# A change to a kernel

A Trainium2 kernel in Tile for eight cores. Each change is traced through the code before it is run; then its result is given, and at the end why.

## The inputs

From the reference program:

~~~python
kernel_name = 'mk_xattn_seq_d1_seqx_r4_0c7efa'
~~~

The reference program's inputs, by name, type and shape, before any split over the cores:

~~~text
x: bfloat16 [32, 100, 320]
ctx_768: bfloat16 [32, 361, 192]
L0_xattn_n1_g: bfloat16 [320]
L0_xattn_n1_b: bfloat16 [320]
L0_xattn_q1: bfloat16 [320, 320]
L0_xattn_k1: bfloat16 [320, 320]
L0_xattn_v1: bfloat16 [320, 320]
L0_xattn_o1_w: bfloat16 [320, 320]
L0_xattn_o1_b: bfloat16 [320]
L0_xattn_n2_g: bfloat16 [320]
L0_xattn_n2_b: bfloat16 [320]
L0_xattn_q2: bfloat16 [320, 320]
L0_xattn_k2: bfloat16 [192, 320]
L0_xattn_v2: bfloat16 [192, 320]
L0_xattn_o2_w: bfloat16 [320, 320]
L0_xattn_o2_b: bfloat16 [320]
L0_xattn_n3_g: bfloat16 [320]
L0_xattn_n3_b: bfloat16 [320]
L0_xattn_ff_w1: bfloat16 [320, 2560]
L0_xattn_ff_b1: bfloat16 [2560]
L0_xattn_ff_w2: bfloat16 [1280, 320]
L0_xattn_ff_b2: bfloat16 [320]
~~~

## The kernel

This version passes the check below.

~~~python
from contextlib import ExitStack
from concourse import bass, mybir
F32 = mybir.dt.float32
BF16 = mybir.dt.bfloat16
I32 = mybir.dt.int32
ACT = mybir.ActivationFunctionType
ALU = mybir.AluOpType
ENG = mybir.EngineType
B = 4
N = 100
D = 320
DP = 384
H = 20
JP = 366
CTX = 192
EPS = 1e-5
JT = (121, 120, 120)
U_SELF = (
    ((0, ((0, 0), (1, 0))), (1, ((0, 0), (1, 0)))),
    ((2, ((0, 0), (1, 0))), (3, ((0, 0), (1, 0)))),
    ((0, ((2, 0),)), (1, ((2, 0),))),
)
_BL = [(m, t) for m in range(3) for t in range(3)]
U_CROSS = tuple(
    ((ga, tuple(bl[i:i + 2])), (ga + 1, tuple(bl[i:i + 2])))
    for ga, bl in ((0, _BL), (2, _BL[:6])) for i in range(0, len(bl), 2)
)
def input_shard_spec():
    b8 = ("core_a", "core_b", "hbm")
    return {"x": (b8, None, None), "ctx_768": (b8, None, None)}
def kernel(tc, ins, outs):
    nc = tc.nc
    out = outs[0]
    P = "L0_xattn_"
    with ExitStack() as es:
        const = es.enter_context(tc.sbuf_pool(name="const", bufs=1))
        work = es.enter_context(tc.sbuf_pool(name="work", bufs=3))
        ps_s = es.enter_context(tc.psum_pool(name="ps_s", bufs=2))
        ps_o = es.enter_context(tc.psum_pool(name="ps_o", bufs=2))
        ps_m = es.enter_context(tc.psum_pool(name="ps_m", bufs=2))
        es.enter_context(tc.manual_schedule(engines={ENG.Activation}))
        x0 = const.tile([N, B, D], BF16, name="x0")
        xv = ins["x"][:, :, :].rearrange("b n d -> n b d")
        vec = const.tile([32, DP], BF16, name="vec")
        w = {}
        def load_w(eng, key, n=D):
            t = const.tile([128, 3, max(n, DP)], BF16, name="w_" + key)
            src = ins[P + key]
            eng.dma_start(out=t[:, 0:2, 0:n], in_=src[0:256, :].rearrange("(c p) n -> p c n", p=128))
            eng.dma_start(out=t[0:64, 2, 0:n], in_=src[256:320, :])
            w[key] = t
        nc.gpsimd.memset(vec[:, :], 0.0)
        nc.sync.dma_start(out=x0[:, 0:2, :], in_=xv[:, 0:2, :])
        for i, k in enumerate(("n1_g", "n1_b", "n2_g", "n2_b", "n3_g", "n3_b")):
            (nc.sync if i < 2 else nc.gpsimd).dma_start(out=vec[i:i + 1, 0:D], in_=ins[P + k][None, :])
        ctx = const.tile([128, B, 3, CTX], BF16, name="ctx")
        nc.gpsimd.memset(ctx[96:128, :, :, :], 0.0)
        load_w(nc.scalar, "q1")
        load_w(nc.scalar, "k1")
        load_w(nc.scalar, "v1")
        cv = ins["ctx_768"]
        nc.sync.dma_start(
            out=ctx[0:120, 0:2, :, :].rearrange("p b t c -> p b (t c)"),
            in_=cv[0:2, 0:360, :].rearrange("b (p t) c -> p b (t c)", t=3))
        nc.sync.dma_start(out=ctx[120:121, :, 0, :], in_=cv[:, 360:361, :].rearrange("b o c -> o b c"))
        wk2 = const.tile([96, 2, DP], BF16, name="wk2")
        wv2 = const.tile([96, 2, D], BF16, name="wv2")
        nc.sync.dma_start(out=wk2[:, :, 0:D], in_=ins[P + "k2"][:, :].rearrange("(c p) n -> p c n", p=96))
        nc.sync.dma_start(out=wv2[:], in_=ins[P + "v2"][:, :].rearrange("(c p) n -> p c n", p=96))
        nc.sync.dma_start(out=x0[:, 2:4, :], in_=xv[:, 2:4, :])
        load_w(nc.sync, "o1_w")
        load_w(nc.sync, "q2")
        nc.sync.dma_start(
            out=ctx[0:120, 2:4, :, :].rearrange("p b t c -> p b (t c)"),
            in_=cv[2:4, 0:360, :].rearrange("b (p t) c -> p b (t c)", t=3))
        load_w(nc.sync, "o2_w")
        load_w(nc.sync, "ff_w1", 2560)
        w2 = const.tile([128, 10, D], BF16, name="w2")
        nc.sync.dma_start(out=w2[:], in_=ins[P + "ff_w2"][:, :].rearrange("(c p) n -> p c n", p=128))
        b2 = const.tile([N, D], BF16, name="b2")
        ident = const.tile([128, 128], BF16, name="ident")
        nc.vector.memset(ident[:], 0.0)
        nc.gpsimd.affine_select(out=ident[:], in_=ident[:], compare_op=ALU.not_equal, fill=1.0,
                                base=0, pattern=[[-1, 128]], channel_multiplier=1)
        pidx = const.tile([128, 1], I32, name="pidx")
        nc.gpsimd.iota(pidx[:], pattern=[[0, 1]], base=0, channel_multiplier=1)
        par_i = const.tile([128, 1], I32, name="par_i")
        nc.vector.tensor_scalar(par_i[:], pidx[:], 4, 1, op0=ALU.logical_shift_right, op1=ALU.bitwise_and)
        mask = const.tile([128, 2], F32, name="mask")
        nc.vector.tensor_copy(mask[:, 1:2], par_i[:])
        nc.vector.tensor_scalar(mask[:, 0:1], mask[:, 1:2], -1.0, 1.0, op0=ALU.mult, op1=ALU.add)
        mhalf = const.tile([N, 1], F32, name="mhalf")
        nc.vector.memset(mhalf[:], -0.5)
        wk2p = wk2
        nc.gpsimd.memset(wk2p[:, :, D:DP], 0.0)
        for k in ("q1", "k1", "q2"):
            nc.gpsimd.memset(w[k][:, :, D:DP], 0.0)
        for k in ("q1", "k1", "v1"):
            nc.vector.memset(w[k][64:128, 2, :], 0.0)
        zt = [const.tile([N, DP], BF16, name=f"z{i}") for i in range(4)]
        at = [const.tile([N, DP], BF16, name=f"a{i}") for i in range(4)]
        for t in zt + at:
            nc.gpsimd.memset(t[:, D + 1:DP], 0.0)
            nc.gpsimd.memset(t[:, D:D + 1], 1.0)
        for k, bk in (("o1_w", "o1_b"), ("q2", None), ("o2_w", "o2_b"), ("ff_w1", "ff_b1")):
            nc.gpsimd.memset(w[k][64:128, 2, :], 0.0)
            if bk is not None:
                nc.gpsimd.dma_start(out=w[k][64:65, 2, 0:ins[P + bk].shape[0]], in_=ins[P + bk][None, :])
        nc.gpsimd.dma_start(out=b2[:], in_=ins[P + "ff_b2"][None, :].broadcast_to([N, D]))
        z_n = [0, 0]
        v1 = [const.tile([128, H, 17], BF16, name=f"v1_{b}") for b in range(B)]
        v2 = [const.tile([128, 3, H, 17], BF16, name=f"v2_{b}") for b in range(B)]
        pt = [const.tile([128, 2, 432], BF16, name=f"pt{i}") for i in range(4)]
        for t in pt:
            nc.gpsimd.memset(t[:, :, 200:432], 0.0)
        for b in range(B):
            nc.gpsimd.memset(v1[b][:, :, 16:17], 1.0)
            nc.gpsimd.memset(v2[b][:, :, :, 16:17], 1.0)
        pt_n = [0]
        gb = const.tile([128, 3, 8], F32, name="gb")
        pv = ps_m.tile([128, 3, 8], BF16, tag="m", name="pv")
        for m in range(3):
            nc.tensor.transpose(pv[:, m, 0:6], vec[0:6, m * 128:(m + 1) * 128], ident[0:6, 0:6])
        nc.vector.tensor_copy(gb[:, :, 0:6], pv[:, :, 0:6])
        ctxT = [const.tile([96, 2, JP], BF16, name=f"ctxT{b}") for b in range(B)]
        k2T = [const.tile([128, 3, JP], BF16, name=f"k2T{b}") for b in range(B)]
        every = [const.tile([N, 8, D], BF16, name=f"every{b}") for b in range(B)]
        mine = [const.tile([N, D], BF16, name=f"mine{b}") for b in range(B)]
        def per_b(shape, dt, name):
            return [const.tile(shape, dt, name=f"{name}{b}") for b in range(B)]
        hT = [per_b([128, 3, N], BF16, f"h{i}T") for i in range(3)]
        aT = [per_b([128, 3, N], BF16, f"a{i}T") for i in range(2)]
        k1T = per_b([128, 3, N], BF16, "k1T")
        qp = [per_b([128, 3, 2, N], BF16, f"q{i}p") for i in range(2)]
        x1 = per_b([N, D], F32, "x1_")
        x2 = per_b([N, D], F32, "x2_")
        x3 = per_b([N, D], F32, "x3_")
        ffT = per_b([128, 10, N], BF16, "ffT")
        xin = [x0[:, b, :] for b in range(B)]
        def ctx_prep(b, act_v):
            for c in range(2):
                p = ps_m.tile([128, 512], BF16, tag="m", name="pctx")
                for t in range(3):
                    nc.tensor.transpose(p[0:96, t * 122:(t + 1) * 122],
                                        ctx[0:122, b, t, c * 96:(c + 1) * 96], ident[0:122, 0:122])
                nc.vector.tensor_copy(ctxT[b][:, c, :], p[0:96, 0:JP])
            for m in range(3):
                p = ps_m.tile([128, 512], F32, tag="m", name="pk2")
                for c in range(2):
                    nc.tensor.matmul(p[:, 0:JP], wk2[:, c, m * 128:(m + 1) * 128], ctxT[b][:, c, :],
                                     start=c == 0, stop=c == 1)
                nc.vector.tensor_copy(k2T[b][:, m, :], p[:, 0:JP])
            for t in range(3):
                p = ps_m.tile([128, 512], F32, tag="m", name="pv2")
                for c in range(2):
                    nc.tensor.matmul(p[0:122, 0:D], ctxT[b][:, c, t * 122:(t + 1) * 122], wv2[:, c, :],
                                     start=c == 0, stop=c == 1)
                o, i = v2[b][0:122, t, :, 0:16], p[0:122, 0:D].rearrange("p (h d) -> p h d", h=H)
                if act_v:
                    nc.scalar.copy(o, i)
                else:
                    nc.vector.tensor_copy(o, i)
        def ln_T(x, h, li):
            st = work.tile([N, 6], F32, name="st")
            mv = work.tile([N, 2], F32, name="mv")
            nc.vector.bn_stats(st[:], x)
            nc.vector.bn_aggr(mv[:], st[:])
            ve = work.tile([N, 1], F32, name="ve")
            nc.vector.tensor_scalar(ve[:], mv[:, 1:2], EPS, None, op0=ALU.add)
            rs = work.tile([N, 1], F32, name="rs")
            nc.gpsimd.tensor_tensor(rs[:], ve[:], mhalf[:], op=ALU.pow)
            z = zt[z_n[0] % 4]
            z_n[0] += 1
            nc.vector.tensor_scalar(z[:, 0:D], x, mv[:, 0:1], rs[:], op0=ALU.subtract, op1=ALU.mult)
            p = ps_m.tile([128, 3, N], BF16, tag="m", name="pln")
            for m in range(3):
                nc.tensor.transpose(p[:, m, :], z[:, m * 128:(m + 1) * 128], ident[0:N, 0:N])
            nc.vector.tensor_scalar(h[:, 0, :], p[:, 0, :], gb[:, 0, 2 * li:2 * li + 1],
                                    gb[:, 0, 2 * li + 1:2 * li + 2], op0=ALU.mult, op1=ALU.add)
            nc.vector.tensor_scalar(h[:, 1, :], p[:, 1, :], gb[:, 1, 2 * li:2 * li + 1],
                                    gb[:, 1, 2 * li + 1:2 * li + 2], op0=ALU.mult, op1=ALU.add)
            nc.vector.tensor_scalar(h[:, 2, :], p[:, 2, :], gb[:, 2, 2 * li:2 * li + 1],
                                    gb[:, 2, 2 * li + 1:2 * li + 2], op0=ALU.mult, op1=ALU.add)
        def proj_T(wt, h):
            p = ps_m.tile([128, 3, N], F32, tag="m", name="pq")
            for m in range(3):
                for k in range(3):
                    nc.tensor.matmul(p[:, m, :], wt[:, k, m * 128:(m + 1) * 128], h[:, k, :],
                                     start=k == 0, stop=k == 2)
            return p
        def q_evac(p, q):
            nc.vector.tensor_tensor(
                q[:], p[:].unsqueeze(2).broadcast_to([128, 3, 2, N]),
                mask[:].unsqueeze(1).unsqueeze(3).broadcast_to([128, 3, 2, N]), op=ALU.mult)
        def scores(units, kT, vt, q, po):
            first = True
            nj = 122 if units is U_CROSS else N
            for unit in units:
                s = ps_s.tile([128, 2, 512], F32, tag="s", name="s")
                nb = len(unit[0][1])
                for i in range(nb):
                    for t, (g, blocks) in enumerate(unit):
                        m, j = blocks[i]
                        nc.tensor.matmul(
                            s[0:nj, t, i * 200:(i + 1) * 200], kT[32 * g:32 * g + 32, m, j * 122:j * 122 + nj],
                            q[32 * g:32 * g + 32, m, :, :].rearrange("p a n -> p (a n)"),
                            start=True, stop=True, tile_position=(32 * g, 0))
                pe = pt[pt_n[0] % len(pt)]
                pt_n[0] += 1
                nc.scalar.activation(pe[0:nj, :, 0:200 * nb], s[0:nj, :, 0:200 * nb], ACT.Exp, scale=0.25)
                for t, (g, blocks) in enumerate(unit):
                    for i, (m, j) in enumerate(blocks):
                        jn = JT[j] if units is U_CROSS else N
                        for par in range(2):
                            h = 8 * m + 2 * g + par
                            o = i * 200 + par * 100
                            v = vt[0:jn, j, h, :] if units is U_CROSS else vt[0:jn, h, :]
                            nc.tensor.matmul(po[:, h * 17:h * 17 + 17], pe[0:jn, t, o:o + 128], v,
                                             start=first, stop=True, skip_group_check=True)
                            first = False
        def attn_out(po, wo, aTt, res, xout):
            ov = po[0:N, 0:340].rearrange("p (h e) -> p h e", e=17)
            r = work.tile([N, H], F32, name="r")
            nc.vector.reciprocal(r[:], ov[:, :, 16])
            a = at[z_n[1] % 4]
            z_n[1] += 1
            nc.vector.tensor_tensor(a[:, 0:D].rearrange("p (h e) -> p h e", e=16), ov[:, :, 0:16],
                                    r[:].unsqueeze(2).broadcast_to([N, H, 16]), op=ALU.mult)
            p = ps_m.tile([128, 3, N], BF16, tag="m", name="pat")
            for m in range(3):
                nc.tensor.transpose(p[:, m, :], a[:, m * 128:(m + 1) * 128], ident[0:N, 0:N])
            nc.vector.tensor_copy(aTt[:], p[:])
            q = ps_m.tile([128, 512], F32, tag="m", name="po_")
            for k in range(3):
                nc.tensor.matmul(q[0:N, 0:D], aTt[:, k, :], wo[:, k, 0:D], start=k == 0, stop=k == 2)
            nc.vector.tensor_tensor(xout, q[0:N, 0:D], res, op=ALU.add)
        def S1(b):
            h = hT[0][b]
            ln_T(xin[b], h, 0)
            q_evac(proj_T(w["q1"], h), qp[0][b])
            p = proj_T(w["k1"], h)
            nc.vector.tensor_copy(k1T[b][:], p[:])
            p = ps_m.tile([128, 512], F32, tag="m", name="pv1")
            for k in range(3):
                nc.tensor.matmul(p[0:N, 0:D], h[:, k, :], w["v1"][:, k, 0:D], start=k == 0, stop=k == 2)
            nc.scalar.copy(v1[b][0:N, :, 0:16], p[0:N, 0:D].rearrange("p (h d) -> p h d", h=H))
        def A1(b):
            po = ps_o.tile([128, 512], F32, tag="o", name="o")
            scores(U_SELF, k1T[b], v1[b], qp[0][b], po)
            return po
        def O1(b, po):
            attn_out(po, w["o1_w"], aT[0][b], xin[b], x1[b][:])
            ln_T(x1[b][:], hT[1][b], 1)
            q_evac(proj_T(w["q2"], hT[1][b]), qp[1][b])
        def A2(b):
            po = ps_o.tile([128, 512], F32, tag="o", name="o")
            scores(U_CROSS, k2T[b], v2[b], qp[1][b], po)
            return po
        def O2(b, po):
            attn_out(po, w["o2_w"], aT[1][b], x1[b][:], x2[b][:])
            ln_T(x2[b][:], hT[2][b], 2)
            nc.vector.memset(hT[2][b][64:65, 2, :], 1.0)
            nc.gpsimd.tensor_tensor(x3[b][:], x2[b][:], b2[:], op=ALU.add)
        def F(b):
            for half in range(2):
                p = ps_s.tile([128, 2, 512], F32, tag="s", name="pff")
                for ag in (1, 0):
                    for u in range(5):
                        c0 = ag * 1280 + (5 * half + u) * 128
                        for k in range(3):
                            nc.tensor.matmul(p[:, ag, u * N:(u + 1) * N], w["ff_w1"][:, k, c0:c0 + 128], hT[2][b][:, k, :],
                                             start=k == 0, stop=k == 2)
                ge = work.tile([128, 500], BF16, name="ge")
                nc.scalar.activation(ge[:], p[:, 1, 0:500], ACT.Gelu)
                nc.vector.tensor_tensor(ffT[b][:, 5 * half:5 * half + 5, :].rearrange("p u n -> p (u n)"),
                                        p[:, 0, 0:500], ge[:], op=ALU.mult)
            p = ps_m.tile([128, 512], F32, tag="m", name="py")
            for k in range(10):
                nc.tensor.matmul(p[0:N, 0:D], ffT[b][:, k, :], w2[:, k, :], start=k == 0, stop=k == 9)
            nc.vector.tensor_tensor(mine[b][:], p[0:N, 0:D], x3[b][:], op=ALU.add)
        S1(0)
        S1(1)
        oa0 = A1(0)
        oa1 = A1(1)
        O1(0, oa0)
        ctx_prep(0, True)
        O1(1, oa1)
        S1(2)
        ob0 = A2(0)
        ctx_prep(1, False)
        S1(3)
        oa2 = A1(2)
        O2(0, ob0)
        ob1 = A2(1)
        O1(2, oa2)
        oa3 = A1(3)
        ctx_prep(2, False)
        O2(1, ob1)
        ob2 = A2(2)
        O1(3, oa3)
        ctx_prep(3, False)
        F(0)
        F(1)
        ob3 = A2(3)
        O2(2, ob2)
        O2(3, ob3)
        F(2)
        F(3)
        with tc.collective(replica_groups=[list(range(8))], shared_outs=[e[:] for e in every], sems=B) as cc:
            for b in range(B):
                inc = cc.remote_dma_broadcast_einops(
                    every[b][:], mine[b][:], remote_sem=cc.sems[b], repeat="R p f -> S p R f")
                cc.wait_inc(cc.sems[b], inc, acquire=[every[b][:]])
        for b in range(B):
            eng = nc.sync if b % 2 == 0 else nc.scalar
            eng.dma_start(out=out[:, :, :].rearrange("(r b) n d -> b n r d", b=B)[b], in_=every[b][:])
~~~

## The check

Each version is built for the chip and then run in the instruction-level simulator with its race detector on. The run must end, and the outputs must be finite and agree with the reference within bounds. A version can fail by a data race, a semaphore race, a deadlock, NaN or inf, wrong values, a read of memory that it has not written, or a refusal by the build. The simulator fills memory that was never written with NaN and refuses most reads of bytes that still belong to an earlier tile. Tile gives a tile its slot at its first write; tiles of one tag take their slots in the order in which the code first writes them, while other ready work may be reordered; a deadlock over slots is found when the kernel is built.

## Change 1, to the kernel above

~~~diff
--- before.py
+++ after.py
@@ -39,9 +39,23 @@
         ps_o = es.enter_context(tc.psum_pool(name="ps_o", bufs=2))
         ps_m = es.enter_context(tc.psum_pool(name="ps_m", bufs=2))
         es.enter_context(tc.manual_schedule(engines={ENG.Activation}))
+        ident = const.tile([128, 128], BF16, name="ident")
+        nc.vector.memset(ident[:], 0.0)
+        nc.gpsimd.affine_select(out=ident[:], in_=ident[:], compare_op=ALU.not_equal, fill=1.0,
+                                base=0, pattern=[[-1, 128]], channel_multiplier=1)
+        pidx = const.tile([128, 1], I32, name="pidx")
+        nc.gpsimd.iota(pidx[:], pattern=[[0, 1]], base=0, channel_multiplier=1)
+        mhalf = const.tile([N, 1], F32, name="mhalf")
+        nc.vector.memset(mhalf[:], -0.5)
+        zt = const.tile([N, 4, DP], BF16, name="zt")
+        at = const.tile([N, 4, DP], BF16, name="at")
+        nc.vector.memset(zt[:, :, D:DP], 0.0)
+        nc.vector.memset(zt[:, :, D:D + 1], 1.0)
+        z_n = [0, 0]
         x0 = const.tile([N, B, D], BF16, name="x0")
         xv = ins["x"][:, :, :].rearrange("b n d -> n b d")
-        vec = const.tile([32, DP], BF16, name="vec")
+        vec = const.tile([6, DP], BF16, name="vec")
+        nc.vector.memset(vec[:, D:DP], 0.0)
         w = {}
         def load_w(eng, key, n=D):
             t = const.tile([128, 3, max(n, DP)], BF16, name="w_" + key)
@@ -49,79 +63,62 @@
             eng.dma_start(out=t[:, 0:2, 0:n], in_=src[0:256, :].rearrange("(c p) n -> p c n", p=128))
             eng.dma_start(out=t[0:64, 2, 0:n], in_=src[256:320, :])
             w[key] = t
-        nc.gpsimd.memset(vec[:, :], 0.0)
-        nc.sync.dma_start(out=x0[:, 0:2, :], in_=xv[:, 0:2, :])
-        for i, k in enumerate(("n1_g", "n1_b", "n2_g", "n2_b", "n3_g", "n3_b")):
-            (nc.sync if i < 2 else nc.gpsimd).dma_start(out=vec[i:i + 1, 0:D], in_=ins[P + k][None, :])
         ctx = const.tile([128, B, 3, CTX], BF16, name="ctx")
-        nc.gpsimd.memset(ctx[96:128, :, :, :], 0.0)
+        cv = ins["ctx_768"]
+        def load_ctx(b):
+            nc.sync.dma_start(out=ctx[0:120, b, :, :].rearrange("p t c -> p (t c)"),
+                              in_=cv[b, 0:360, :].rearrange("(p t) c -> p (t c)", t=3))
+        nc.sync.dma_start(out=x0[:, 0:1, :], in_=xv[:, 0:1, :])
+        for i, k in enumerate(("n1_g", "n1_b")):
+            nc.gpsimd.dma_start(out=vec[i:i + 1, 0:D], in_=ins[P + k][None, :])
         load_w(nc.scalar, "q1")
-        load_w(nc.scalar, "k1")
-        load_w(nc.scalar, "v1")
-        cv = ins["ctx_768"]
-        nc.sync.dma_start(
-            out=ctx[0:120, 0:2, :, :].rearrange("p b t c -> p b (t c)"),
-            in_=cv[0:2, 0:360, :].rearrange("b (p t) c -> p b (t c)", t=3))
+        nc.sync.dma_start(out=x0[:, 1:2, :], in_=xv[:, 1:2, :])
+        load_ctx(0)
         nc.sync.dma_start(out=ctx[120:121, :, 0, :], in_=cv[:, 360:361, :].rearrange("b o c -> o b c"))
         wk2 = const.tile([96, 2, DP], BF16, name="wk2")
         wv2 = const.tile([96, 2, D], BF16, name="wv2")
+        load_w(nc.scalar, "k1")
+        load_w(nc.scalar, "v1")
         nc.sync.dma_start(out=wk2[:, :, 0:D], in_=ins[P + "k2"][:, :].rearrange("(c p) n -> p c n", p=96))
         nc.sync.dma_start(out=wv2[:], in_=ins[P + "v2"][:, :].rearrange("(c p) n -> p c n", p=96))
         nc.sync.dma_start(out=x0[:, 2:4, :], in_=xv[:, 2:4, :])
+        load_ctx(1)
         load_w(nc.sync, "o1_w")
+        for i, k in enumerate(("n2_g", "n2_b", "n3_g", "n3_b")):
+            nc.sync.dma_start(out=vec[i + 2:i + 3, 0:D], in_=ins[P + k][None, :])
         load_w(nc.sync, "q2")
-        nc.sync.dma_start(
-            out=ctx[0:120, 2:4, :, :].rearrange("p b t c -> p b (t c)"),
-            in_=cv[2:4, 0:360, :].rearrange("b (p t) c -> p b (t c)", t=3))
+        load_ctx(2)
+        load_ctx(3)
         load_w(nc.sync, "o2_w")
         load_w(nc.sync, "ff_w1", 2560)
         w2 = const.tile([128, 10, D], BF16, name="w2")
         nc.sync.dma_start(out=w2[:], in_=ins[P + "ff_w2"][:, :].rearrange("(c p) n -> p c n", p=128))
         b2 = const.tile([N, D], BF16, name="b2")
-        ident = const.tile([128, 128], BF16, name="ident")
-        nc.vector.memset(ident[:], 0.0)
-        nc.gpsimd.affine_select(out=ident[:], in_=ident[:], compare_op=ALU.not_equal, fill=1.0,
-                                base=0, pattern=[[-1, 128]], channel_multiplier=1)
-        pidx = const.tile([128, 1], I32, name="pidx")
-        nc.gpsimd.iota(pidx[:], pattern=[[0, 1]], base=0, channel_multiplier=1)
+        for b in range(B):
+            nc.vector.memset(ctx[96:128, b, 1:3, :], 0.0)
+            nc.vector.memset(ctx[96:128, b, 0, :], 0.0)
+        for k in ("q1", "k1", "v1"):
+            nc.vector.memset(w[k][64:128, 2, :], 0.0)
+        for k in ("q1", "k1"):
+            nc.vector.memset(w[k][:, :, D:DP], 0.0)
+        nc.vector.memset(wk2[:, :, D:DP], 0.0)
         par_i = const.tile([128, 1], I32, name="par_i")
         nc.vector.tensor_scalar(par_i[:], pidx[:], 4, 1, op0=ALU.logical_shift_right, op1=ALU.bitwise_and)
         mask = const.tile([128, 2], F32, name="mask")
         nc.vector.tensor_copy(mask[:, 1:2], par_i[:])
         nc.vector.tensor_scalar(mask[:, 0:1], mask[:, 1:2], -1.0, 1.0, op0=ALU.mult, op1=ALU.add)
-        mhalf = const.tile([N, 1], F32, name="mhalf")
-        nc.vector.memset(mhalf[:], -0.5)
-        wk2p = wk2
-        nc.gpsimd.memset(wk2p[:, :, D:DP], 0.0)
-        for k in ("q1", "k1", "q2"):
-            nc.gpsimd.memset(w[k][:, :, D:DP], 0.0)
-        for k in ("q1", "k1", "v1"):
-            nc.vector.memset(w[k][64:128, 2, :], 0.0)
-        zt = [const.tile([N, DP], BF16, name=f"z{i}") for i in range(4)]
-        at = [const.tile([N, DP], BF16, name=f"a{i}") for i in range(4)]
-        for t in zt + at:
-            nc.gpsimd.memset(t[:, D + 1:DP], 0.0)
-            nc.gpsimd.memset(t[:, D:D + 1], 1.0)
-        for k, bk in (("o1_w", "o1_b"), ("q2", None), ("o2_w", "o2_b"), ("ff_w1", "ff_b1")):
-            nc.gpsimd.memset(w[k][64:128, 2, :], 0.0)
-            if bk is not None:
-                nc.gpsimd.dma_start(out=w[k][64:65, 2, 0:ins[P + bk].shape[0]], in_=ins[P + bk][None, :])
-        nc.gpsimd.dma_start(out=b2[:], in_=ins[P + "ff_b2"][None, :].broadcast_to([N, D]))
-        z_n = [0, 0]
-        v1 = [const.tile([128, H, 17], BF16, name=f"v1_{b}") for b in range(B)]
-        v2 = [const.tile([128, 3, H, 17], BF16, name=f"v2_{b}") for b in range(B)]
-        pt = [const.tile([128, 2, 432], BF16, name=f"pt{i}") for i in range(4)]
-        for t in pt:
-            nc.gpsimd.memset(t[:, :, 200:432], 0.0)
-        for b in range(B):
-            nc.gpsimd.memset(v1[b][:, :, 16:17], 1.0)
-            nc.gpsimd.memset(v2[b][:, :, :, 16:17], 1.0)
+        v1 = const.tile([128, B, H, 17], BF16, name="v1")
+        v2 = const.tile([128, B, 3, H, 17], BF16, name="v2")
+        pt = const.tile([128, 4, 2, 432], BF16, name="pt")
         pt_n = [0]
         gb = const.tile([128, 3, 8], F32, name="gb")
-        pv = ps_m.tile([128, 3, 8], BF16, tag="m", name="pv")
-        for m in range(3):
-            nc.tensor.transpose(pv[:, m, 0:6], vec[0:6, m * 128:(m + 1) * 128], ident[0:6, 0:6])
-        nc.vector.tensor_copy(gb[:, :, 0:6], pv[:, :, 0:6])
+        def gb_prep(part):
+            i0, n = (0, 2) if part == 0 else (0, 6)
+            pv = ps_m.tile([128, 3, 8], BF16, tag="m", name="pv")
+            for m in range(3):
+                nc.tensor.transpose(pv[:, m, 0:n], vec[0:n, m * 128:(m + 1) * 128], ident[0:n, 0:n])
+            lo = 0 if part == 0 else 2
+            nc.vector.tensor_copy(gb[:, :, lo:n], pv[:, :, lo:n])
         ctxT = [const.tile([96, 2, JP], BF16, name=f"ctxT{b}") for b in range(B)]
         k2T = [const.tile([128, 3, JP], BF16, name=f"k2T{b}") for b in range(B)]
         every = [const.tile([N, 8, D], BF16, name=f"every{b}") for b in range(B)]
@@ -155,7 +152,7 @@
                 for c in range(2):
                     nc.tensor.matmul(p[0:122, 0:D], ctxT[b][:, c, t * 122:(t + 1) * 122], wv2[:, c, :],
                                      start=c == 0, stop=c == 1)
-                o, i = v2[b][0:122, t, :, 0:16], p[0:122, 0:D].rearrange("p (h d) -> p h d", h=H)
+                o, i = v2[0:122, b, t, :, 0:16], p[0:122, 0:D].rearrange("p (h d) -> p h d", h=H)
                 if act_v:
                     nc.scalar.copy(o, i)
                 else:
@@ -169,7 +166,7 @@
             nc.vector.tensor_scalar(ve[:], mv[:, 1:2], EPS, None, op0=ALU.add)
             rs = work.tile([N, 1], F32, name="rs")
             nc.gpsimd.tensor_tensor(rs[:], ve[:], mhalf[:], op=ALU.pow)
-            z = zt[z_n[0] % 4]
+            z = zt[:, z_n[0] % 4, :]
             z_n[0] += 1
             nc.vector.tensor_scalar(z[:, 0:D], x, mv[:, 0:1], rs[:], op0=ALU.subtract, op1=ALU.mult)
             p = ps_m.tile([128, 3, N], BF16, tag="m", name="pln")
@@ -205,7 +202,7 @@
                             s[0:nj, t, i * 200:(i + 1) * 200], kT[32 * g:32 * g + 32, m, j * 122:j * 122 + nj],
                             q[32 * g:32 * g + 32, m, :, :].rearrange("p a n -> p (a n)"),
                             start=True, stop=True, tile_position=(32 * g, 0))
-                pe = pt[pt_n[0] % len(pt)]
+                pe = pt[:, pt_n[0] % 4]
                 pt_n[0] += 1
                 nc.scalar.activation(pe[0:nj, :, 0:200 * nb], s[0:nj, :, 0:200 * nb], ACT.Exp, scale=0.25)
                 for t, (g, blocks) in enumerate(unit):
@@ -222,7 +219,7 @@
             ov = po[0:N, 0:340].rearrange("p (h e) -> p h e", e=17)
             r = work.tile([N, H], F32, name="r")
             nc.vector.reciprocal(r[:], ov[:, :, 16])
-            a = at[z_n[1] % 4]
+            a = at[:, z_n[1] % 4, :]
             z_n[1] += 1
             nc.vector.tensor_tensor(a[:, 0:D].rearrange("p (h e) -> p h e", e=16), ov[:, :, 0:16],
                                     r[:].unsqueeze(2).broadcast_to([N, H, 16]), op=ALU.mult)
@@ -243,10 +240,10 @@
             p = ps_m.tile([128, 512], F32, tag="m", name="pv1")
             for k in range(3):
                 nc.tensor.matmul(p[0:N, 0:D], h[:, k, :], w["v1"][:, k, 0:D], start=k == 0, stop=k == 2)
-            nc.scalar.copy(v1[b][0:N, :, 0:16], p[0:N, 0:D].rearrange("p (h d) -> p h d", h=H))
+            nc.scalar.copy(v1[0:N, b, :, 0:16], p[0:N, 0:D].rearrange("p (h d) -> p h d", h=H))
         def A1(b):
             po = ps_o.tile([128, 512], F32, tag="o", name="o")
-            scores(U_SELF, k1T[b], v1[b], qp[0][b], po)
+            scores(U_SELF, k1T[b], v1[:, b], qp[0][b], po)
             return po
         def O1(b, po):
             attn_out(po, w["o1_w"], aT[0][b], xin[b], x1[b][:])
@@ -254,7 +251,7 @@
             q_evac(proj_T(w["q2"], hT[1][b]), qp[1][b])
         def A2(b):
             po = ps_o.tile([128, 512], F32, tag="o", name="o")
-            scores(U_CROSS, k2T[b], v2[b], qp[1][b], po)
+            scores(U_CROSS, k2T[b], v2[:, b], qp[1][b], po)
             return po
         def O2(b, po):
             attn_out(po, w["o2_w"], aT[1][b], x1[b][:], x2[b][:])
@@ -278,12 +275,33 @@
             for k in range(10):
                 nc.tensor.matmul(p[0:N, 0:D], ffT[b][:, k, :], w2[:, k, :], start=k == 0, stop=k == 9)
             nc.vector.tensor_tensor(mine[b][:], p[0:N, 0:D], x3[b][:], op=ALU.add)
+        def late_consts():
+            nc.gpsimd.memset(w["q2"][:, :, D:DP], 0.0)
+            nc.gpsimd.memset(at[:, :, D:DP], 0.0)
+            nc.gpsimd.memset(at[:, :, D:D + 1], 1.0)
+            for k, bk in (("o1_w", "o1_b"), ("q2", None), ("o2_w", "o2_b"), ("ff_w1", "ff_b1")):
+                nc.gpsimd.memset(w[k][64:128, 2, :], 0.0)
+                if bk is not None:
+                    nc.gpsimd.dma_start(out=w[k][64:65, 2, 0:ins[P + bk].shape[0]], in_=ins[P + bk][None, :])
+            nc.gpsimd.dma_start(out=b2[:], in_=ins[P + "ff_b2"][None, :].broadcast_to([N, D]))
+            for b in range(B):
+                nc.gpsimd.memset(hT[2][b][64:128, 2, :], 0.0)
+        def mid_consts():
+            nc.gpsimd.memset(pt[:, :, :, 200:228], 0.0)
+            nc.gpsimd.memset(pt[:, :, :, 400:428], 0.0)
+            nc.gpsimd.memset(v1[:, :, :, 16:17], 1.0)
+            nc.gpsimd.memset(v2[:, :, :, :, 16:17], 1.0)
+        S1(0)
+        gb_prep(0)
+        ctx_prep(0, True)
+        mid_consts()
         S1(0)
         S1(1)
+        gb_prep(1)
+        late_consts()
         oa0 = A1(0)
         oa1 = A1(1)
         O1(0, oa0)
-        ctx_prep(0, True)
         O1(1, oa1)
         S1(2)
         ob0 = A2(0)
~~~

### Trace

1. Hunks in order.
 - Hunk 1: `ident`, `pidx`, `mhalf` move to the top. `zt` and `at` become single tiles `[N, 4, DP]`, and vector memsets fill `zt[:, :, D:DP]`. `vec` shrinks to `[6, DP]`.
 - Hunk 2: the `ctx` memset moves from GpSimd before the loads to Vector after them, and `load_ctx(b)` loads per batch. The `vec` loads are reordered. `v1`, `v2`, `pt` become single tiles. The `gb` fill becomes `gb_prep(part)`. Many memsets leave this place.
 - Hunks 3 to 9: indexing only, `v2[0:122, b, ...]`, `zt[:, z_n[0] % 4, :]`, `pt[:, pt_n[0] % 4]`, `at[:, ...]`, `v1[0:N, b, ...]`, `v1[:, b]`, `v2[:, b]`.
 - Hunk 10: `late_consts()`, `mid_consts()`, and a new call order that begins `S1(0)`, `gb_prep(0)`, `ctx_prep(0, True)`, `mid_consts()`, `S1(0)`, `S1(1)`, `gb_prep(1)`, `late_consts()`.

2. `zt`: `nc.vector.memset(zt[:, :, D:DP], 0.0)`, then column 320 is set to 1.0. `ln_T` writes `z[:, 0:D]` and transposes `z[:, m * 128:(m + 1) * 128]`, for m=2 columns 256 to 383. Columns 256 to 319 come from `ln_T` and 320 to 383 from the memsets. All bytes of slots 0 to 3 are covered. The extra `S1(0)` only shifts `z_n` by one.

3. `vec` and `gb_prep`: the memset covers columns 320 to 383 of six rows, and the DMAs fill columns 0 to 319. `gb_prep(0)` transposes rows 0 to 1 into `pv[:, m, 0:2]` and copies columns 0 to 1. `gb_prep(1)` transposes rows 0 to 5 and copies columns 2 to 5. Each byte read is traced to a write earlier in the code. Inside `gb_prep` nothing is missing.

4. Is `gb` written before its first reader? The tile is made by `gb = const.tile([128, 3, 8], F32, name="gb")`. The old lines after it filled it at once with `nc.vector.tensor_copy(gb[:, :, 0:6], pv[:, :, 0:6])`. That copy now sits only inside `gb_prep`, whose definition executes nothing.
 The first call after all definitions is `S1(0)`. It runs `ln_T(xin[b], h, 0)`, which issues `nc.vector.tensor_scalar(h[:, 0, :], p[:, 0, :], gb[:, 0, 2 * li:2 * li + 1], gb[:, 0, 2 * li + 1:2 * li + 2], ...)` with li=0, so it reads `gb[:, 0, 0:1]` and `gb[:, 0, 1:2]`.
 No earlier line writes any byte of `gb`. The only writers are `gb_prep(0)`, the second call, and `gb_prep(1)`, later still.
 Dependencies follow code order, so this read has no producer to wait for, and the later write is ordered after the read instead. Reordering of ready work does not rescue it. The tile has not even had its first write when it is read. This is a read of never-written memory on every schedule.

5. Does the second `S1(0)` hide it? It recomputes `hT[0][0]`, `qp[0][0]`, `k1T[0]` and `v1` for batch 0 after `gb_prep(0)`, so the final data of batch 0 would be right. The first read still takes place, and the bytes read are NaN fill. The repeat does not remove the finding.

6. The `ctx` fill. Old order: `nc.gpsimd.memset(ctx[96:128, :, :, :], 0.0)` came before the loads, so rows 96 to 120 were overwritten by data. New order: `load_ctx(0)`, the row 120 DMA, `load_ctx(1)`, `load_ctx(2)`, `load_ctx(3)`, and only then
 `nc.vector.memset(ctx[96:128, b, 1:3, :], 0.0)` and `nc.vector.memset(ctx[96:128, b, 0, :], 0.0)`.
 For b=0, `load_ctx(0)` fills rows 0 to 119. The memsets overlap rows 96 to 119 and are ordered after it as write after write. Together with row 120, the 25 tail rows of t=0 and 24 rows each of t=1 and t=2 become zero: 73 of 361 context positions. `scores` still sums `jn` = 121 or 120 rows, so those 73 positions enter cross attention with zero key and value and weight exp(0). That is finite and wrong for every batch, b=3 included.

7. Is step 6 a race instead? The accesses are to the same tile on Vector and a DMA queue, and Tile generates the semaphores for write after write. The result is deterministic, so it counts as wrong values, met only at the final comparison.

8. Weight fills: `w[k][64:128, 2, :]` for q1, k1, v1 covers rows 64 to 127 of chunk 2, and the DMA wrote rows 0 to 63, so no data is lost. `w[k][:, :, D:DP]` and `wk2[:, :, D:DP]` lie outside columns 0 to 319. In `late_consts` the memset of rows 64 to 127 precedes the bias DMA into row 64 in code, and it comes before `O1(0, oa0)`. `at` is filled there too, before its first transpose in `O1`. These close.

9. `pt`: exp writes columns 0 to 200*nb. The matmul reads `pe[0:jn, t, o:o + 128]` with o up to 100 for nb=1 (reach 228) and 300 for nb=2 (reach 428). `mid_consts` fills 200 to 227 and 400 to 427 before `A1(0)`. With nb=2 everything to 428 is written; with nb=1 everything to 228. Stale finite columns reach only output partitions 100 to 127, which `ov = po[0:N, ...]` drops. It closes.

10. `v1` and `v2`: the first `S1(0)` and `ctx_prep(0, True)` write columns 0 to 15 of each head, and `mid_consts` writes column 16 afterwards, with no overlap. `A1(0)` reads `v1[0:100, h, :]` after both. `A2(0)` reads `v2` rows up to 120 after both. Complete.

11. `hT[2][b][64:128, 2, :]` is memset in `late_consts`, but `ln_T` later writes all 128 rows of chunk 2, and `nc.vector.memset(hT[2][b][64:65, 2, :], 1.0)` follows that. Harmless.

12. Engines and memory: the new memsets are Vector or GpSimd on SBUF only, and GpSimd touches no PSUM. The merged tiles hold the same bytes as the separate ones, and `vec` shrinks only in partitions, so space does not grow.

13. Weighing. Two certain faults stand. The read of `gb` in the first `S1(0)` before any write (step 4) is met near the start of the run, or already while building. The zeroed context rows (step 6) would show only in the outputs. NaN on the way would be the consequence of the first fault, while the read of unwritten bytes is the fault itself. The forecast is an unwritten read of `gb`.

Verdict before the run: it reads memory that it has not written, or goes out of bounds (chance of passing: 2 in 100).

### Result

The version read memory that it had not written, or went out of bounds.

~~~text
concourse.bass_interp.WorkerFailure: Worker process crashed during simulation: 1 (exit code 1), 2 (exit code 1), 3 (exit code 1), 4 (exit code 1), 5 (exit code 1), 6 (exit code 1), 7 (exit code 1), 8 (exit code 1)
Worker 1 raised RuntimeError: Attempt to read data for sbuf tensor gb_192 (id: 30) accessed memory that's uninitialized
(The other workers' errors are in this exception's `raised`, and on stderr.)
~~~

## Trying a fix

Step 4 found the fault: `gb_192` in all eight workers' crash is the tile `gb`, read by the first `S1(0)` before `gb_prep(0)`. The repeat already does that work, so the first call goes. Step 6 also holds: the `ctx` memsets must precede the loads.

~~~diff
--- before.py
+++ after.py
@@ -65,4 +65,7 @@
             w[key] = t
         ctx = const.tile([128, B, 3, CTX], BF16, name="ctx")
+        for b in range(B):
+            nc.vector.memset(ctx[96:128, b, 1:3, :], 0.0)
+            nc.vector.memset(ctx[96:128, b, 0, :], 0.0)
         cv = ins["ctx_768"]
         def load_ctx(b):
@@ -95,7 +98,4 @@
         nc.sync.dma_start(out=w2[:], in_=ins[P + "ff_w2"][:, :].rearrange("(c p) n -> p c n", p=128))
         b2 = const.tile([N, D], BF16, name="b2")
-        for b in range(B):
-            nc.vector.memset(ctx[96:128, b, 1:3, :], 0.0)
-            nc.vector.memset(ctx[96:128, b, 0, :], 0.0)
         for k in ("q1", "k1", "v1"):
             nc.vector.memset(w[k][64:128, 2, :], 0.0)
@@ -292,5 +292,4 @@
             nc.gpsimd.memset(v1[:, :, :, 16:17], 1.0)
             nc.gpsimd.memset(v2[:, :, :, :, 16:17], 1.0)
-        S1(0)
         gb_prep(0)
         ctx_prep(0, True)
~~~

`gb_prep(0)` now writes columns 0 and 1 of `gb` before the remaining `S1(0)`, and `gb_prep(1)` writes columns 2 to 5 before `O1`. The `ctx` loads overwrite the zeros in rows 96 to 120 and leave only the padding zero. No tile is added, so the space is unchanged. The remaining risk is a race in the new order of calls, hidden until now. Chance of passing: 90 in 100.

The patched version passed the check.

The run confirms both edits together; neither was tested alone, and the patched version was not run on a chip. The patch cures both faults, giving up the fill of `ctx` behind its loads, which now wait for the memsets.

"all eight workers' crash": all eight crashed, but only Worker 1's printed text names `gb_192`. "rows 96 to 120": row 120 is loaded only at `t` 0; at 1 and 2 it stays zero padding.

## Why change 1 failed

The rule is the check's: most SBUF reads, this `tensor_scalar` read of `gb` among them, need an earlier write. In the original kernel the straight-line `nc.vector.tensor_copy(gb[:, :, 0:6], pv[:, :, 0:6])` ran before every call.

By the code, a chip would read leftover bytes, but the second `S1(0)` rewrites what the first computed before `A1(0)`, so this fault alone leaves outputs unharmed (not run). The later zeroing of loaded `ctx` rows would corrupt outputs separately (not run).

The trace in hindsight. The forecast was right. Step 4 decided it, naming `gb` and the early `S1(0)`.

Step 1 miscounts: it says "Hunks 3 to 9: indexing only" and "Hunk 10". The diff has nine hunks: 3 to 8 hold the indexing, and the ninth adds `late_consts`, `mid_consts` and the new calls.

Step 13 left open "or already while building"; the message settles it, since the workers crashed during simulation.

The second fault, step 6, recounts as 25 + 24 + 24 = 73 of 361 positions. No run shows it alone.

To carry over. When straight-line setup is moved into a function, check that each part of the tile it fills is written by a call that precedes the first read of that part; here columns 0 and 1 of `gb` need `gb_prep(0)` and columns 2 to 5 need `gb_prep(1)`. When a zero fill moves past a load, check which loaded rows it now overwrites.
